# A change to a kernel

A Trainium2 kernel in raw Bass for eight cores. Each change is traced through the code before it is run; then its result is given, and at the end why.

## The inputs

From the reference program:

~~~python
kernel_name = 'mk_adj_preln_d4_adj_r2_ff6ac5'
~~~

The reference program's inputs, by name, type and shape, before any split over the cores:

~~~text
x: float32 [8, 1024, 128]
adj: int32 [1024, 1024]
L0_gnn_Wq: float32 [128, 128]
L0_gnn_bq: float32 [128]
L0_gnn_Wk: float32 [128, 128]
L0_gnn_bk: float32 [128]
L0_gnn_Wv: float32 [128, 128]
L0_gnn_bv: float32 [128]
L0_gnn_Wo: float32 [128, 128]
L0_gnn_bo: float32 [128]
L0_gnn_gamma: float32 [128]
L0_gnn_beta: float32 [128]
L1_gnn_W: float32 [128, 128]
L1_gnn_a: float32 [256, 1]
L2_gnn_W: float32 [128, 128]
L2_gnn_a: float32 [256, 1]
L3_gnn_mlp1_w: float32 [128, 256]
L3_gnn_mlp1_b: float32 [256]
L3_gnn_mlp2_w: float32 [256, 128]
L3_gnn_mlp2_b: float32 [128]
L3_gnn_W_fc: float32 [256, 256]
L3_gnn_a_fc: float32 [512, 1]
L3_gnn_W_hand: float32 [128, 128]
L3_gnn_a_hand: float32 [256, 1]
~~~

## The kernel

This version passes the check below. Parts that the changes do not touch are left out, as marked.

~~~python
import math
from contextlib import ExitStack
import concourse.bass as bass
from concourse import mybir
F32 = mybir.dt.float32
F32R = mybir.dt.float32r
BF16 = mybir.dt.bfloat16
I32 = mybir.dt.int32
ALU = mybir.AluOpType
ACT = mybir.ActivationFunctionType
AX_X = mybir.AxisListType.X
P = 128
N = 1024
F = 128
NT = N // P
PAIRS = NT // 2
PW = 2 * P
HEADS = 4
D = F // HEADS
HALF = 512
HALF_TILES = HALF // P
QC = 4
PIECES = ((0, HALF, 8, 0), (HALF, PW, 4, 8), (HALF + PW, PW, 4, 12))
# ... lines 24 to 29 stand in the diff
AHEAD = 2
WT_RING = 3
CONSTS = 7
NBIAS_AT = 12
# ... lines 34 to 36 left out
W2 = 2 * F
GATS = 3
# ... lines 39 to 45 left out
LOWEST_WEIGHT = math.exp(-2.0 * CLIP)
SCORE_SCALE = 1.0 / math.sqrt(D)
S1, MINUS_S1, STEEP_S1 = F, F + 1, F + 2
FE = F + 3
def layout(widths):
    at, out = 0, {}
# ... lines 52 to 55 left out
FIRST, FIRST_W = layout([("wq", F), ("wk", F), ("wv", F), ("bv", F), ("bq", 1), ("bk", 1)])
LATER, LATER_W = layout(
# ... lines 58 to 66 left out
    def sem(self, name):
        self.sems += 1
        return self.nc.alloc_semaphore(name)
class Norm:
# ... lines 71 to 86 left out
    def vector_stats(self, dve, t):
        dve.wait_ge(self.x_ready, t + 1)
        dve.bn_stats(self.stats[:, t, :], self.x[:, t, :]).then_inc(self.stats_made, 1)
    def vector_mean(self, dve, t):
        dve.wait_ge(self.stats_made, t + 1)
        dve.bn_aggr(self.mv[:, t, :], self.stats[:, t, :]).then_inc(self.mv_made, 1)
    def vector_eps(self, dve, t0, t1):
        dve.wait_ge(self.mv_made, t1)
        dve.tensor_scalar(self.var_eps[:, t0:t1], self.mv[:, t0:t1, 1], LN_EPS, None,
                          ALU.add).then_inc(self.eps_added, t1 - t0)
# ... lines 97 to 106 left out
    def vector_scale(self, dve, t):
        dve.wait_ge(self.rstd_made, t + 1)
        dve.tensor_scalar(self.y[:, t, :], self.x[:, t, :], self.mv[:, t, 0:1], self.rstd[:, t:t + 1],
                          ALU.subtract, ALU.mult).then_inc(self.y_made, 1)
# ... lines 111 to 123 left out
class ZNorm(Norm):
# ... lines 125 to 127 left out
    def vector_stats(self, dve, t):
        self.att.wait_z(dve, t)
        dve.bn_stats(self.stats[:, t, :], self.att.z(t)).then_inc(self.stats_made, 1)
class Gat:
    def __init__(self, c, tag, k, kind, x, x_in, x_out, norm, ps, w, nbias, shared, hT=None, hT_made=None):
        self.k, self.kind, self.x, self.x_in, self.x_out, self.norm = k, kind, x, x_in, x_out, norm
        self.w, self.nbias, self.m = w, nbias, shared
        self.turned, self.acc, self.prep, self.preps, self.own = ps
        self.hT = hT if hT is not None else c.sb(f"{tag}_hT", [P, N])
# ... lines 137 to 143 left out
        self.rden = c.sb(f"{tag}_rden", [P, NT])
        self.s2_done = c.sem(f"{tag}_s2_done")
# ... lines 146 to 151 left out
        self.t_made = c.sem(f"{tag}_t_made")
# ... lines 153 to 156 left out
        self.rden_made = c.sem(f"{tag}_rden_made")
        if kind != "hand":
            self.yT_done = c.sem(f"{tag}_yT_done")
        self.out_made = c.sem(f"{tag}_out_made")
        if kind == "elu":
            self.rest_made = c.sem(f"{tag}_rest_made")
        if kind == "hand":
            self.ev_made = c.sem(f"{tag}_ev_made")
            self.cut_made = c.sem(f"{tag}_cut_made")
            self.exp2_made = c.sem(f"{tag}_exp2_made")
            self.rest_made = c.sem(f"{tag}_rest_made")
            self.sum_made = c.sem(f"{tag}_sum_made")
    def shares(self, p):
        return self.preps <= p < self.own
    def tensor_turn(self, pe, p):
        self.norm.wait_y(pe, 2 * p + 2)
        if self.shares(p):
            pe.wait_ge(self.s2_made, p - self.preps + 1)
        for q in range(2):
            last = pe.transpose(self.prep(p)[0][:, q * P:(q + 1) * P], self.norm.y[:, 2 * p + q, :], self.w["ident"])
        last.then_inc(self.yT_done, 1)
    def scalar_hT(self, act, p):
        act.wait_ge(self.yT_done, p + 1)
        act.activation(self.hT[:, p * PW:(p + 1) * PW], self.prep(p)[0][:, 0:PW], ACT.Relu).then_inc(self.hT_made, 1)
    def tensor_s2(self, pe, p):
        pe.wait_ge(self.hT_made, p + 1)
        if self.shares(p):
# ... lines 184 to 189 stand in the diff
        if self.kind == "hand" and p < self.own:
            pe.wait_ge(self.s2_made, p + 1)
        for q in range(2):
            t = 2 * p + q
            last = pe.matmul(self.prep(p)[1][:, q * FE:(q + 1) * FE], self.hT[:, t * P:(t + 1) * P],
                             self.w["later"][:, LATER[f"W{self.k}"]], start=True, stop=True)
        last.then_inc(self.H_done, 1)
    def tensor_products(self, pe, p):
        self.tensor_s2(pe, p)
        self.tensor_H(pe, p)
    def scalar_s2(self, act, p):
        act.wait_ge(self.s2_done, p + 1)
        act.activation(self.s2row[:, p * PW:(p + 1) * PW], self.prep(p)[0][:, 0:PW], ACT.Copy).then_inc(self.s2_made, 1)
    def scalar_H(self, act, p):
        act.wait_ge(self.H_done, p + 1)
        act.activation(self.H[:, 2 * p:2 * p + 2, :], self.prep(p)[1][:, 0:2 * FE].rearrange("p (t f) -> p t f", t=2),
                       ACT.Copy).then_inc(self.H_made, 1)
    def scalar_products(self, act, p):
        self.scalar_s2(act, p)
        self.scalar_H(act, p)
    def vector_max(self, dve, t):
        if t == 0:
            dve.wait_ge(self.s2_made, PAIRS)
            dve.wait_ge(self.w["nbias_made"], NT)
        if t >= 2:
            dve.wait_ge(self.t_made, t - 1)
        dve.tensor_tensor_reduce(self.m["y"][:, t % 2, :], self.s2row[:], self.nbias[:, t, :], 0.25, LOWEST,
                                 ALU.subtract, ALU.max, self.u[:, t:t + 1]).then_inc(self.y_max, 1)
    def vector_shift(self, dve, t):
        dve.wait_ge(self.y_max, t + 1)
        dve.wait_ge(self.H_made, t // 2 + 1)
        one = slice(t, t + 1)
        dve.scalar_tensor_tensor(out=self.below[:, one], in0=self.u[:, one], scalar=-4.0 * SLOPE,
                                 in1=self.H[:, t, STEEP_S1:STEEP_S1 + 1], op0=ALU.mult,
                                 op1=ALU.add).then_inc(self.below_made, 1)
    def vector_scores(self, dve, t):
        one = slice(t, t + 1)
        if t >= 2:
            dve.wait_ge(self.pr_made, t - 1)
        dve.scalar_tensor_tensor(out=self.m["t"][:, t % 2, :], in0=self.s2row[:],
                                 scalar=self.H[:, t, MINUS_S1:MINUS_S1 + 1], in1=self.m["y"][:, t % 2, :],
                                 op0=ALU.max, op1=ALU.add).then_inc(self.t_made, 1)
# ... lines 232 to 234 left out
    def vector_rden(self, dve, t):
        dve.wait_ge(self.pr_made, t + 1)
        dve.reciprocal(self.rden[:, t:t + 1], self.den[:, t:t + 1]).then_inc(self.rden_made, 1)
    def vector_finish(self, dve, t):
        m = self.m
        if self.kind == "plain":
            dve.wait_ge(self.weighed, t + 1)
            dve.wait_ge(self.rden_made, t + 1)
            dve.scalar_tensor_tensor(out=self.x[:, t, :], in0=self.acc(t), scalar=self.rden[:, t:t + 1],
                                     in1=self.x[:, t, :], op0=ALU.mult, op1=ALU.add).then_inc(self.x_out, 1)
        elif self.kind == "elu":
            dve.wait_ge(self.out_made, t + 1)
            dve.scalar_tensor_tensor(out=m["part"][:, t, :], in0=m["ev"][:, t, :], scalar=1.0, in1=m["rv"][:, t, :],
                                     op0=ALU.min, op1=ALU.add).then_inc(self.rest_made, 1)
# ... lines 249 to 283 stand in the diff
                self.vector_max(dve, t)
                self.vector_shift(dve, t)
                self.vector_scores(dve, t)
            if 1 <= t <= NT:
                self.vector_rden(dve, t - 1)
# ... lines 289 to 292 left out
    def vector_late(self, dve, norm):
# ... lines 294 to 299 left out
        for p in range(PAIRS):
            first, second = 2 * p, 2 * p + 1
            if p == 1:
                self.vector_rden(dve, NT - 1)
            self.vector_out(dve, first)
# ... lines 305 to 310 stand in the diff
                    norm.vector_scale(dve, t)
                self.vector_out(dve, second)
            self.vector_x(dve, second)
            norm.vector_statistics(dve, first, second + 1)
            if 0 < p < PAIRS - 1:
# ... lines 316 to 319 left out
    def vector_out(self, dve, t):
        if self.kind == "elu":
            m = self.m
            dve.wait_ge(self.out_made, t + 1)
            dve.scalar_tensor_tensor(out=m["part"][:, t, :], in0=m["ev"][:, t, :], scalar=1.0, in1=m["rv"][:, t, :],
                                     op0=ALU.min, op1=ALU.add).then_inc(self.rest_made, 1)
    def vector_x(self, dve, t):
        m = self.m
        if self.kind == "elu":
            dve.wait_ge(self.rest_made, t + 1)
            dve.scalar_tensor_tensor(out=self.x[:, t, :], in0=m["part"][:, t, :], scalar=-1.0, in1=self.x[:, t, :],
                                     op0=ALU.add, op1=ALU.add).then_inc(self.x_out, 1)
        else:
            dve.wait_ge(self.out_made, t + 1)
            dve.tensor_tensor(self.x[:, t, :], self.x[:, t, :], m["rv"][:, t, :], ALU.add).then_inc(self.x_out, 1)
    def scalar_exp(self, act, t):
        m = self.m
        act.wait_ge(self.t_made, t + 1)
# ... lines 338 to 347 left out
    def scalar_outs(self, act, t):
        act.wait_ge(self.weighed, t + 1)
        act.wait_ge(self.rden_made, t + 1)
        one = self.rden[:, t:t + 1]
        if self.kind == "plain":
            act.activation(self.m["rv"][:, t, :], self.acc(t), ACT.Copy, scale=one).then_inc(self.out_made, 1)
            return
        exp = act.activation(self.m["ev"][:, t, :], self.acc(t), ACT.Exp, scale=one)
# ... lines 356 to 365 stand in the diff
            if t >= 1:
                self.scalar_evacuate(act, t - 1)
# ... lines 368 to 380 stand in the diff
                self.scalar_exp(act, t)
            if 0 <= t - 1 < NT:
                self.scalar_evacuate(act, t - 1)
            if t < NT:
# ... lines 385 to 390 left out
    def tensor_turned(self, pe, t):
        pe.wait_ge(self.pr_made, t + 1)
        if t == 0:
            pe.wait_ge(self.H_made, PAIRS)
# ... lines 395 to 400 left out
    def tensor_warm(self, pe):
        pe.wait_ge(self.H_made, PAIRS)
        for made, count in ((self.y_max, 1), (self.t_made, 1)):
            pe.wait_ge(made, count)
# ... lines 405 to 410 left out
    def tensor_weigh(self, pe, t):
        pe.wait_ge(self.prT_made, t + 1)
        if t >= 2:
            pe.wait_ge(self.out_made, t - 1)
# ... lines 415 to 418 left out
    def tensor(self, pe, early, late):
        self.tensor_warm(pe)
        for t in range(NT + 7):
            if t < NT:
                self.tensor_turned(pe, t)
            if t == 0:
                self.tensor_fill(pe)
            early(t)
# ... lines 427 to 437 stand in the diff
        self.norm, self.w, self.x_in = norm, w, x_in
        self.yT_ps, self.f1_ps, self.cols_ps, self.o1_ps, self.H_ps, self.acc, self.gT_ps, self.m2_ps = ps
        self.hT = c.sb(f"{tag}_hT", [P, N])
        self.o1T = c.sb(f"{tag}_o1T", [P, 2, N])
        self.H = c.sb(f"{tag}_H", [P, NT, W2 + 3])
# ... lines 443 to 449 left out
        self.rden = c.sb(f"{tag}_rden", [P, NT])
        self.v, self.ev, self.g, self.g2T = shared
        self.o2T = c.sb(f"{tag}_o2T", [P, N])
        self.o2m1 = c.sb(f"{tag}_o2_less_1", [P, NT, F])
# ... lines 454 to 470 left out
        self.rden_made = c.sem(f"{tag}_rden_made")
        self.v_made = c.sem(f"{tag}_v_made")
        self.exp1_made = c.sem(f"{tag}_exp1_made")
        self.cut_made = c.sem(f"{tag}_cut_made")
        self.exp2_made = c.sem(f"{tag}_exp2_made")
        self.g_made = c.sem(f"{tag}_g_made")
        self.gT_done = c.sem(f"{tag}_gT_done")
        self.g2T_made = c.sem(f"{tag}_g2T_made")
        self.m2_done = c.sem(f"{tag}_m2_done")
# ... lines 480 to 485 stand in the diff
            pe.wait_ge(self.o1_made, 2)
        for q in range(2):
            last = pe.transpose(self.yT_ps(p)[:, q * P:(q + 1) * P], self.norm.y[:, 2 * p + q, :], self.w["ident"])
        last.then_inc(self.yT_done, 1)
    def scalar_hT(self, act, p):
        act.wait_ge(self.yT_done, p + 1)
        act.activation(self.hT[:, p * PW:(p + 1) * PW], self.yT_ps(p), ACT.Relu).then_inc(self.hT_made, 1)
# ... lines 493 to 499 left out
    def scalar_o1(self, act, p):
        act.wait_ge(self.o1_done, p + 1)
        b1 = self.w["later"][:, LATER["b1"]]
        for c in range(2):
            act.activation(self.o1T[:, c, p * PW:(p + 1) * PW], self.o1_ps(p)[:, c, :], ACT.Relu,
                           bias=b1[:, c:c + 1]).then_inc(self.o1_made, 1)
    def tensor_cols(self, pe):
        pe.wait_ge(self.x_in, NT - 1)
        pe.wait_ge(self.o1_made, 2 * PAIRS)
# ... lines 509 to 519 left out
    def tensor_H(self, pe, t):
        pe.wait_ge(self.o1_made, 2 * (t // 2) + 2)
        if t in H_AFTER:
            pe.wait_ge(self.H_made, H_AFTER[t])
        if t == 6:
            pe.wait_ge(self.cols_made, 1)
        if t == 7:
            pe.wait_ge(self.x_in, NT)
        at = 0 if t < HALF_TILES else 2
        wfc = self.w["later"][:, LATER["wfc"]].rearrange("p (c n) -> p c n", c=2)
        for c in range(2):
            last = pe.matmul(self.H_ps(t)[:, at:W2 + 2], self.o1T[:, c, t * P:(t + 1) * P], wfc[:, c, at:W2 + 2],
                             start=(c == 0), stop=(c == 1))
        last.then_inc(self.H_done, 1)
    def scalar_H(self, act, t):
        at = 0 if t < HALF_TILES else 2
        act.wait_ge(self.H_done, t + 1)
        act.activation(self.H[:, t, at:W2 + 2], self.H_ps(t)[:, at:W2 + 2], ACT.Copy).then_inc(self.H_made, 1)
    def tensor_f1(self, pe, t0, t1):
        pe.wait_ge(self.H_made, min(t1, HALF_TILES))
# ... lines 540 to 567 left out
    def scalar_factors(self, act):
        act.wait_ge(self.mG_made, 2)
        act.activation(self.E[:], self.H[:, :, 1], ACT.Exp, bias=self.mG[:, 0:1], scale=STEEP).then_inc(self.ED_made, 1)
        act.activation(self.D[:], self.H[:, :, 1], ACT.Exp, bias=self.mG[:, 1:2], scale=SLOPE).then_inc(self.ED_made, 1)
        for k in range(2):
            half = slice(k * HALF, (k + 1) * HALF)
# ... lines 574 to 606 stand in the diff
            if t >= 3:
                self.vector_g2T(dve, t - 1)
            self.vector_cut(dve, t)
# ... lines 610 to 629 stand in the diff
                       bias=self.w["minus1"][:]).then_inc(self.o2_made, 1)
    def scalar(self, act, hand):
        for t in range(NT - 1):
            self.scalar_exp1(act, t)
# ... lines 634 to 636 left out
            if t == 4:
                hand.scalar_s2(act, 0)
                self.scalar_o2(act, 0)
            if t == 5:
                hand.scalar_H(act, 0)
                self.scalar_o2T(act, 1)
# ... lines 643 to 656 stand in the diff
    def tensor_weigh(self, pe, t):
        if t >= 4:
            pe.wait_ge(self.v_made, t - 3)
        if t == 1:
            pe.wait_ge(self.F_made, 2)
        for j in range(NT):
# ... lines 663 to 666 left out
            last = pe.matmul(self.acc(t), self.prT[:, j, t * P:(t + 1) * P], self.H[:, j, 2:W2 + 3], start=(j == 0),
                             stop=(j == NT - 1))
        last.then_inc(self.acc_done, 1)
    def tensor_gT(self, pe, t):
        pe.wait_ge(self.g_made, t + 1)
# ... lines 672 to 679 stand in the diff
            pe.wait_ge(self.o2_made, p)
        w2 = self.w["later"][:, LATER["w2"]].rearrange("p (c n) -> p c n", c=2)
        for c in range(2):
            last = pe.matmul(self.m2_ps(p), w2[:, c, :], self.g2T[:, c, p * PW:(p + 1) * PW], start=(c == 0), stop=(c == 1))
        last.then_inc(self.m2_done, 1)
    def tensor_nat(self, pe, p):
        pe.wait_ge(self.o2T_made, p + 1)
        for q in range(2):
            t = 2 * p + q
            last = pe.transpose(self.m2_ps(p)[:, q * P:(q + 1) * P], self.o2T[:, t * P:(t + 1) * P], self.w["ident"])
        last.then_inc(self.nat_done, 1)
    def tensor(self, pe, hand):
        pe.wait_ge(self.w["ones_made"], 1)
        for t in range(NT):
# ... lines 694 to 703 left out
            if t == 5:
                hand.tensor_H(pe, 0)
                self.tensor_mlp2(pe, 1)
            if t == 6:
                hand.tensor_s2(pe, 1)
# ... lines 709 to 719 stand in the diff
class Jobs:
    def __init__(self):
        self.pre = [("turn", 0, 0), ("q", 0, 0), ("k", 0, 0), ("v", 0, 0), ("turn", 1, 0)]
        self.front = [("k", 1, 0), ("v", 1, 0)]
        self.at = [[] for _ in range(UNITS + 1)]
# ... lines 725 to 745 left out
        first = [6, 0, 1, 4]
        last = [6, 7, 6, 7, 4, 2, 7, 6, 4, 2, 3]
# ... lines 748 to 763 left out
class Attention:
    def __init__(self, c, tmp, tag, x, x_out, norm, y, ps, w, clip_high, adj, first, nbias):
        sb = lambda name, shape, dt=F32: c.sb(f"{tag}_{name}", shape, dt, tmp)
        self.x, self.x_out, self.norm, self.y = x, x_out, norm, y
        self.psum = ps
        self.scores, self.sums = ps[:, 0:4, :], ps[:, 5, :]
        self.w, self.adj, self.first, self.nbias = w, adj, first, nbias
# ... lines 771 to 775 left out
        self.hT = sb("hT", [P, N])
# ... lines 777 to 788 left out
        self.part = sb("part", [P, PARTS, HALF])
# ... lines 790 to 834 left out
    def tensor_job(self, pe, job):
        kind, k, h = job
        i, dst = self.jobs.index[job], self.res(job)
        w, first = self.w, self.first
        cols = slice(k * HALF, (k + 1) * HALF)
# ... lines 840 to 847 left out
        elif kind in "qk":
# ... lines 849 to 856 left out
        elif kind == "setup":
            pe.wait_ge(w["later_here"], 16)
            later = w["later"]
# ... lines 860 to 864 left out
            for c in range(2):
                at = 2 * GATS + 2 * c
# ... lines 867 to 880 left out
        else:
            pe.wait_ge(self.added, ADDS[k])
            start, width, _, _ = PIECES[k]
            for t in range(width // P):
                for s in range(HALF // width):
                    at = s * width + t * P
# ... lines 887 to 890 left out
    def tensor_last_O(self, pe, source):
        self.wait_used(pe, ("R", 3 + source // 2, source % 2))
        rows = self.total[:, 0, :] if source == 0 else self.part[:, part_number(3 + source // 2, source % 2) % PARTS, :]
        for t in range(LAST):
            for s in range(2):
                at = s * PW + t * P
                mm = pe.matmul(self.scores[:, t, 0:F], rows[:, at:at + P], self.w["later"][:, LATER["wo"]],
# ... lines 898 to 902 left out
    def chunks(self, u):
        piece = max(p for p, (_, _, _, unit) in enumerate(PIECES) if unit <= u)
        start, width, _, unit = PIECES[piece]
# ... lines 906 to 925 left out
    def tensor_context(self, pe, u):
        _, width, chunks = self.chunks(u)
# ... lines 928 to 940 left out
        for s, c in enumerate(chunks):
            cols = slice(s * width, (s + 1) * width)
# ... lines 943 to 952 left out
    def tensor(self, pe):
        pe.wait_ge(self.w["ident_made"], 1)
        for made, count in ((0, 3 * WARM), (HALF_TILES, WARM)):
            if made:
                pe.wait_ge(self.norm.stats_made, made)
# ... lines 958 to 987 left out
                if j == ("O", 1, 0):
                    for source in range(2):
                        self.tensor_last_O(pe, source)
                self.tensor_job(pe, j)
# ... lines 992 to 998 stand in the diff
            act.wait_ge(self.qk_done, u + 1)
            if u >= WT_RING:
                act.wait_ge(self.pv_done, u - WT_RING + 1)
            act.activation(self.wt[:, u % WT_RING, 2 * p:2 * p + 2, :], self.scores[:, 2 * p:2 * p + 2, :], ACT.Exp,
                           bias=self.w["minus_clip"][:], scale=SCORE_SCALE).then_inc(self.exp_made, 1)
# ... lines 1004 to 1016 left out
    def scalar_job(self, act, job):
        kind, k, h = job
        if kind in ("turn", "q", "setup", "rows"):
            act.wait_ge(self.work_full, self.jobs.full(job))
        if kind == "turn":
            act.activation(self.hT[:, k * HALF:(k + 1) * HALF], self.res(job),
                           ACT.Relu).then_inc(self.work_used[self.jobs.bank(job)], 1)
        elif kind == "q":
            act.activation(self.qkT["q"][:, k * HALF:(k + 1) * HALF], self.res(job), ACT.Identity,
                           bias=self.first[:, FIRST["bq"]]).then_inc(self.work_used[self.jobs.bank(job)], 1)
# ... lines 1027 to 1034 left out
    def scalar_edge(self, act, c):
        act.wait_ge(self.w["adj_here"][c % ADJ_RING], 16 * (c // ADJ_RING + 1))
        act.activation(self.high_wide[:, c, :], self.adj[:, c % ADJ_RING, 0:HALF], ACT.Identity,
                       bias=self.w["lowest"][:], scale=1.0 - LOWEST_WEIGHT).then_inc(self.wide_made, 1)
    def scalar_hT_bo(self, act):
        act.wait_ge(self.work_full, self.jobs.full(("q", 1, 0)))
        act.wait_ge(self.w["later_here"], 16)
        act.activation(self.hT[:, HALF:N], self.hT[:, HALF:N], ACT.Identity,
                       bias=self.w["later"][:, LATER["boc"]]).then_inc(self.hT_bo, 1)
# ... lines 1044 to 1078 left out
    def vector_edge(self, dve, c):
        dve.wait_ge(self.w["adj_here"][c % ADJ_RING], 16 * (c // ADJ_RING + 1))
        second = self.adj[:, c % ADJ_RING, HALF:N].rearrange("p (q n) -> p q n", q=2)
# ... lines 1082 to 1098 left out
    def vector_job(self, dve, job):
        kind, k, h = job
        if kind in ("turn", "q", "setup", "rows"):
# ... lines 1102 to 1135 left out
        else:
            start, width, _, _ = PIECES[k]
# ... lines 1138 to 1152 left out
    def vector_split(self, dve, g):
        n = GROUPS[g][1]
        cols = self.recT[:, g % 2, :, :].rearrange("p t (h s i) -> p t h s i", h=HEADS, s=2)
# ... lines 1156 to 1171 left out
    def vector_xb(self, dve):
        beta = self.w["later"][:, LATER["beta"]].rearrange("p (o f) -> p o f", o=1).broadcast_to([P, NT, F])
        dve.tensor_tensor(self.xb[:], self.x[:], beta, ALU.add).then_inc(self.xb_made, 1)
# ... lines 1175 to 1182 left out
    def vector_x(self, dve, t):
        dve.wait_ge(self.z_norm.rstd_made, t + 1)
        dve.wait_ge(self.xb_made, 1)
        dve.wait_ge(self.zg_made, t + 1)
        dve.scalar_tensor_tensor(out=self.x[:, t, :], in0=self.hb[:, t, :], scalar=self.z_norm.rstd[:, t:t + 1],
                                 in1=self.xb[:, t, :], op0=ALU.mult, op1=ALU.add).then_inc(self.x_out, 1)
# ... lines 1189 to 1229 left out
                    self.vector_centre(dve, t)
        self.vector_tail(dve, next_norm)
    def vector_tail(self, dve, next_norm):
        z_norm = self.z_norm
# ... lines 1234 to 1239 stand in the diff
        job("R", 3, 1)
# ... lines 1241 to 1247 stand in the diff
        next_norm.vector_minus_mr(dve, 0, HALF_TILES)
        for t in second:
            self.vector_centre(dve, t)
        z_norm.vector_statistics(dve, third[0], NT)
        for t in second:
# ... lines 1253 to 1262 left out
    def gpsimd(self, pool, next_norm):
# ... lines 1264 to 1269 left out
        pool.memset(w["minus1"][:], -1.0).then_inc(self.consts_made, 1)
# ... lines 1271 to 1280 left out
        for i in range(QC):
            pool.tensor_tensor(self.select[:, i, :].rearrange("p (h d) -> p h d", h=HEADS),
                               heads[:, :, 0, i:i + 1].broadcast_to([P, HEADS, D]),
                               heads[:, :, 1, i:i + 1].broadcast_to([P, HEADS, D]), ALU.add).then_inc(self.select_made, 1)
        self.gpsimd_setup(pool)
        second, third = (HALF_TILES, NT - LAST), (NT - LAST, NT)
        for norm, (t0, t1) in ((self.z_norm, (0, HALF_TILES)), (next_norm, (0, HALF_TILES)), (self.z_norm, second),
                               (self.z_norm, third), (next_norm, second), (next_norm, third)):
            norm.gpsimd_rstd(pool, w["minus_half"], t0, t1)
    def gpsimd_setup(self, pool):
        w = self.w
        self.wait_used(pool, ("setup", 0, 0))
        for g in range(GATS):
            wide = w["later"][:, LATER[f"W{g}"]]
            for col, by in ((S1, 1.0), (MINUS_S1, -1.0), (STEEP_S1, STEEP)):
                pool.tensor_scalar(wide[:, col:col + 1], self.setup[:, 2 * g:2 * g + 1], by, 0.0, ALU.mult,
                                   ALU.add).then_inc(w["setup_spread"], 1)
            pool.tensor_copy(w["s2_wide"][:, g, :], self.setup[:, 2 * g + 1:2 * g + 2].broadcast_to([P, P])
                             ).then_inc(w["setup_spread"], 1)
        wfc = w["later"][:, LATER["wfc"]].rearrange("p (c n) -> p c n", c=2)
        for c in range(2):
            at = 2 * GATS + 2 * c
            pool.tensor_copy(wfc[:, c, 0:2], self.setup[:, at:at + 2]).then_inc(w["setup_spread"], 1)
    SETUP_STEPS = 4 * GATS + 2
def program(nc, x_in, adj_in, adjT_in, first_in, later_in, out):
    with ExitStack() as ctx:
# ... lines 1307 to 1309 left out
        later = c.sb("later", [P, LATER_W])
        ident = c.sb("ident", [P, P])
        clip_high = c.sb("clip_high", [P, NT, N])
        nbias = c.sb("nbias", [P, NT, N], BF16)
        bounds = c.sb("bounds", [P, 3])
        w = {"later": later, "ident_t": ident, "ident": ident[:], "s2_wide": c.sb("s2_wide", [P, GATS, P]),
             "minus1": c.sb("minus1", [P, 1]), "far": bounds[:, 0:1],
             "minus_clip": bounds[:, 1:2], "lowest": bounds[:, 2:3],
             "minus_half": c.sb("minus_half", [P, NT])}
# ... lines 1319 to 1324 left out
        x1, x2, x3, x4 = (c.sem(f"x{k}_ready") for k in (1, 2, 3, 4))
        x_loaded = c.sem("x_loaded")
        psum = ctx.enter_context(nc.psum_tensor("psum", [P, 8, HALF], F32))
        norm0 = Norm(c, "ln0", x, y, x_loaded)
        norm1 = Norm(c, "ln1", x, y, x1, by_act=NT - LAST)
        norm2 = Norm(c, "ln2", x, y, x2)
        norm3 = Norm(c, "ln3", x, y, x3)
        turned = lambda t: psum[:, 2 * (t % 2):2 * (t % 2) + 2, :].rearrange("p a n -> p (a n)")
        shared = {}
        def gat_ps(*preps, last=None):
            own = PAIRS if last is None else PAIRS - 1
            prep = lambda p: [psum[:, bank, :] for bank in (last if p >= own else preps[p % len(preps)])]
            return turned, lambda t: psum[:, 4 + t % 2, 0:F], prep, len(preps), own
        gat1 = Gat(c, "gat1", 0, "elu", x, x1, x2, norm1, gat_ps((4, 5), (2, 3)), w, nbias, shared)
        with ExitStack() as tmp:
            first = c.sb("first", [P, FIRST_W], F32, tmp)
# ... lines 1341 to 1347 stand in the diff
                 lambda p: two(psum[:, (6, 0, 1, 6)[p], :]),
                 lambda t: psum[:, (7, 2, 3, 7, 2, 3, 4, 5)[t], 0:W2 + 2],
                 lambda t: psum[:, t % 4, 0:W2 + 1], lambda t: two(psum[:, 4 + t % 2, 0:PW]),
                 lambda p: psum[:, (6, 6, 6, 0)[p], 0:PW])
        fc = Fc(c, "fc", x3, norm3, fc_ps, w, clip_high, (None, None, None, None))
        hand = Gat(c, "hand", 2, "hand", x, x3, x4, None, gat_ps((7, 7), last=(1, 2)), w, nbias, shared, fc.o2T, fc.o2T_made)
# ... lines 1354 to 1357 left out
        fc.v, fc.ev, fc.g = (c.sb(f"fc_{n}", [P, 3, W2]) for n in ("v", "ev", "g"))
        fc.g2T = c.sb("fc_g2T", [P, 2, N])
# ... lines 1360 to 1362 left out
        def _(sp):
# ... lines 1364 to 1368 left out
            sp.dma_start(first[:], first_in).then_inc(w["first_here"], 16)
            for k in range(2):
                sp.wait_ge(x_here[k], 16)
                sp.sem_inc(x_loaded, HALF_TILES)
                if k == 0:
                    for t in range(ADJ_RING):
                        load_adj(adjT_in, t)
                    sp.dma_start(later[:], later_in).then_inc(w["later_here"], 16)
# ... lines 1377 to 1390 left out
            sp.wait_ge(stored, 16 * PAIRS)
        @block.gpsimd
        def _(pool):
            att.gpsimd(pool, norm1)
            pool.wait_ge(x1, NT)
            pool.memset(fc.H[:, :, W2 + 2:W2 + 3], 1.0).then_inc(w["ones_made"], 1)
            for t in range(0, NT, 2):
                norm2.gpsimd_rstd(pool, w["minus_half"], t, t + 2)
# ... lines 1399 to 1407 stand in the diff
                def before(i):
                    if 0 <= i - 1 < NT:
                        norm.vector_stats(dve, i - 1)
                    if EAGER <= i - 1 < NT:
                        norm.vector_mean(dve, i - 1)
# ... lines 1413 to 1416 left out
                def after(i):
# ... lines 1418 to 1421 left out
                    if 0 <= i - 1 < EAGER:
                        norm.vector_eps(dve, i - 1, i)
                return before, after
            att.vector(dve, norm1)
# ... lines 1426 to 1432 stand in the diff
        @block.scalar
        def _(act):
            def gat_early(nxt):
                def early(t):
# ... lines 1437 to 1446 stand in the diff
                    fc.scalar_hT(act, 0)
                if t == NT + 1:
                    fc.scalar_o1(act, 0)
            att.scalar(act, norm1)
# ... lines 1451 to 1478 left out
        def _(pe):
            def gat_early(nxt):
                def early(t):
                    if t == NT:
                        nxt.tensor_turn(pe, 0)
                return early
# ... lines 1485 to 1494 stand in the diff
                    fc.tensor_turn(pe, 0)
            def fc_late(t):
                if t == NT:
                    fc.tensor_o1(pe, 0)
            att.tensor(pe)
            pe.wait_ge(att.ctx_out, UNITS)
            pe.wait_ge(att.sums_out, len(GROUPS))
            att.wait_used(pe, ("O", 1, 0))
# ... lines 1503 to 1513 stand in the diff
                gat1.tensor_s2(pe, p)
            for p in range(2, PAIRS):
                gat1.tensor_H(pe, p)
            gat1.tensor(pe, gat_early(gat2), gat_late(gat2))
# ... lines 1518 to 1530 left out
def kernel(**inputs):
# ... lines 1532 to 1537 left out
    def cols(v):
# ... lines 1539 to 1541 left out
    def side_by_side(parts, where, width):
        block = np.zeros((P, width), np.float32)
        for name, a in parts.items():
            at = where[name]
# ... lines 1546 to 1549 left out
    first = side_by_side({"wq": L0("Wq").T, "wk": L0("Wk").T, "wv": L0("Wv").T, "bv": rows(L0("bv")), "bq": cols(L0("bq")),
# ... lines 1551 to 1563 left out
    later = side_by_side(parts, LATER, LATER_W)
# ... lines 1565 to 1572 left out
~~~

## The check

Each version is built for the chip and then run in the instruction-level simulator with its race detector on. The run must end, and the outputs must be finite and agree with the reference within bounds. A version can fail by a data race, a semaphore race, a deadlock, NaN or inf, wrong values, a read of memory that it has not written, or a refusal by the build. The simulator fills memory that was never written with NaN and refuses most reads of bytes that still belong to an earlier tile.

## Change 1, to the kernel above

~~~diff
--- before.py
+++ after.py
@@ -24,6 +24,7 @@
 UNITS = 16
 GROUPS = ((0, 4), (4, 4), (8, 4), (12, 2), (14, 2))
 LAST = 2
+X_EARLY = 3
 ADJ_RING = 4
 PARTS = 4
 WARM = 8
@@ -184,6 +185,13 @@
             pe.wait_ge(self.H_made, p - self.preps + 1)
         pe.matmul(self.prep(p)[0][:, 0:PW], self.w["s2_wide"][:, self.k, :], self.hT[:, p * PW:(p + 1) * PW], start=True,
                   stop=True).then_inc(self.s2_done, 1)
+    def tensor_last_s2(self, pe, q, half_made):
+        p, at = PAIRS - 1, q * P
+        pe.wait_ge(half_made, 1 if q == 0 else PAIRS)
+        mm = pe.matmul(self.prep(p)[0][:, at:at + P], self.w["s2_wide"][:, self.k, :],
+                       self.hT[:, p * PW + at:p * PW + at + P], start=True, stop=True)
+        if q == 1:
+            mm.then_inc(self.s2_done, 1)
     def tensor_H(self, pe, p):
         if self.shares(p):
             pe.wait_ge(self.H_made, p - self.preps + 1)
@@ -249,35 +257,51 @@
             dve.wait_ge(self.rest_made, t + 1)
             dve.scalar_tensor_tensor(out=self.x[:, t, :], in0=m["part"][:, t, :], scalar=-1.0, in1=self.x[:, t, :],
                                      op0=ALU.add, op1=ALU.add).then_inc(self.x_out, 1)
-        else:
-            dve.wait_ge(self.exp2_made, t + 1)
-            dve.wait_ge(self.rest_made, t + 1)
-            dve.tensor_tensor(m["part"][:, t, :], m["part"][:, t, :], m["ev"][:, t, :],
-                              ALU.add).then_inc(self.sum_made, 1)
-            dve.wait_ge(self.sum_made, t + 1)
-            dve.scalar_tensor_tensor(out=self.x[:, t, :], in0=m["part"][:, t, :], scalar=0.0, in1=self.x[:, t, :],
-                                     op0=ALU.max, op1=ALU.add).then_inc(self.x_out, 1)
-    def vector_cut(self, dve, t):
-        dve.wait_ge(self.ev_made, t + 1)
-        dve.tensor_scalar(self.m["ev"][:, t, :], self.m["ev"][:, t, :], 1.0, None, ALU.min).then_inc(self.cut_made, 1)
-    def vector_hand(self, dve):
+    def vector_cut(self, dve, t0, t1):
+        dve.wait_ge(self.ev_made, t1)
+        ev = self.m["ev"][:, t0:t1, :]
+        dve.tensor_scalar(ev, ev, 1.0, None, ALU.min).then_inc(self.cut_made, t1 - t0)
+    def vector_rest(self, dve, t0, t1, less, less_made):
+        dve.wait_ge(self.out_made, t1)
+        dve.wait_ge(less_made, (t1 + 1) // 2)
+        dve.tensor_tensor(self.m["part"][:, t0:t1, :], self.m["rv"][:, t0:t1, :], less[:, t0:t1, :],
+                          ALU.add).then_inc(self.rest_made, t1 - t0)
+    def vector_sum(self, dve, t0, t1):
+        part = self.m["part"][:, t0:t1, :]
+        dve.wait_ge(self.exp2_made, t1)
+        dve.wait_ge(self.rest_made, t1)
+        dve.tensor_tensor(part, part, self.m["ev"][:, t0:t1, :], ALU.add).then_inc(self.sum_made, t1 - t0)
+    def vector_last_x(self, dve, t0, t1):
+        x = self.x[:, t0:t1, :]
+        dve.wait_ge(self.sum_made, t1)
+        dve.scalar_tensor_tensor(out=x, in0=self.m["part"][:, t0:t1, :], scalar=0.0, in1=x, op0=ALU.max,
+                                 op1=ALU.add).then_inc(self.x_out, t1 - t0)
+    def vector_hand(self, dve, less, less_made):
         for t in range(NT):
             self.vector_max(dve, t)
             self.vector_shift(dve, t)
             self.vector_scores(dve, t)
             if t >= 1:
                 self.vector_rden(dve, t - 1)
-        for t in range(NT - 2):
-            if t == NT - 3:
-                self.vector_rden(dve, NT - 1)
-            self.vector_cut(dve, t)
-        for t in range(3):
-            self.vector_finish(dve, t)
-        self.vector_cut(dve, NT - 2)
-        for t in range(3, NT - 1):
-            self.vector_finish(dve, t)
-        self.vector_cut(dve, NT - 1)
-        self.vector_finish(dve, NT - 1)
+        rest = lambda t0, t1: self.vector_rest(dve, t0, t1, less, less_made)
+        (a0, a1), (b0, b1) = THREES
+        self.vector_cut(dve, a0, a1)
+        rest(a0, a1)
+        self.vector_rden(dve, NT - 1)
+        self.vector_cut(dve, b0, b1)
+        rest(b0, b1)
+        self.vector_sum(dve, a0, a1)
+        self.vector_last_x(dve, a0, a1)
+        self.vector_cut(dve, NT - 2, NT - 1)
+        self.vector_sum(dve, b0, b1)
+        rest(NT - 2, NT - 1)
+        self.vector_last_x(dve, b0, b1)
+        self.vector_cut(dve, NT - 1, NT)
+        self.vector_sum(dve, NT - 2, NT - 1)
+        self.vector_last_x(dve, NT - 2, NT - 1)
+        rest(NT - 1, NT)
+        self.vector_sum(dve, NT - 1, NT)
+        self.vector_last_x(dve, NT - 1, NT)
     def vector(self, dve, before, after):
         for t in range(NT + 6):
             if t < NT:
@@ -305,6 +329,18 @@
             if p < PAIRS - 1:
                 self.vector_out(dve, second)
                 self.vector_x(dve, first)
+            elif self.kind == "elu":
+                self.vector_x(dve, first)
+                norm.vector_stats(dve, first)
+                norm.vector_mean(dve, first)
+                self.vector_out(dve, second)
+                self.vector_x(dve, second)
+                norm.vector_stats(dve, second)
+                norm.vector_mean(dve, second)
+                norm.vector_eps(dve, first, second + 1)
+                for t in (first - 2, first - 1):
+                    norm.vector_scale(dve, t)
+                break
             else:
                 self.vector_x(dve, first)
                 for t in (first - 2, first - 1):
@@ -356,10 +392,10 @@
         if self.kind == "hand":
             exp.then_inc(self.ev_made, 1)
         act.activation(self.m["rv"][:, t, :], self.acc(t), ACT.Relu, scale=one).then_inc(self.out_made, 1)
-    def scalar_exp2(self, act, t):
-        act.wait_ge(self.cut_made, t + 1)
-        ev = self.m["ev"][:, t, :]
-        act.activation(ev, ev, ACT.Exp, bias=self.w["minus1"][:]).then_inc(self.exp2_made, 1)
+    def scalar_exp2(self, act, t0, t1):
+        act.wait_ge(self.cut_made, t1)
+        ev = self.m["ev"][:, t0:t1, :]
+        act.activation(ev, ev, ACT.Exp, bias=self.w["minus1"][:]).then_inc(self.exp2_made, t1 - t0)
     def scalar_hand(self, act):
         for t in range(NT):
             self.scalar_exp(act, t)
@@ -368,13 +404,12 @@
             if t >= 2:
                 self.scalar_outs(act, t - 2)
         self.scalar_evacuate(act, NT - 1)
-        for t in range(3):
-            self.scalar_exp2(act, t)
+        for t0, t1 in THREES:
+            self.scalar_exp2(act, t0, t1)
         self.scalar_outs(act, NT - 2)
-        for t in range(3, NT - 1):
-            self.scalar_exp2(act, t)
+        self.scalar_exp2(act, NT - 2, NT - 1)
         self.scalar_outs(act, NT - 1)
-        self.scalar_exp2(act, NT - 1)
+        self.scalar_exp2(act, NT - 1, NT)
     def scalar(self, act, early, late):
         for t in range(NT + 7):
             if t < NT:
@@ -427,11 +462,7 @@
             if 0 <= t - 1 < NT:
                 self.tensor_weigh(pe, t - 1)
             late(t)
-    def gpsimd_rest(self, pool, t, less, less_made, made):
-        pool.wait_ge(self.out_made, t + 1)
-        pool.wait_ge(less_made, made)
-        pool.tensor_tensor(self.m["part"][:, t, :], self.m["rv"][:, t, :], less[:, t, :],
-                           ALU.add).then_inc(self.rest_made, 1)
+THREES = ((0, 3), (3, 6))
 H_AFTER = {3: 1, 4: 2, 5: 3}
 class Fc:
     def __init__(self, c, tag, x_in, norm, ps, w, big, shared):
@@ -480,6 +511,7 @@
         self.o2T_made = c.sem(f"{tag}_o2T_made")
         self.nat_done = c.sem(f"{tag}_nat_done")
         self.o2_made = c.sem(f"{tag}_o2_made")
+        self.o2T_half = c.sem(f"{tag}_o2T_half")
     def tensor_turn(self, pe, p):
         pe.wait_ge(self.norm.y_made, 2 * p + 2)
         if p == 3:
@@ -574,33 +606,38 @@
             act.wait_ge(self.f1_done, k + 1)
             act.activation(self.F_row[:, half], self.f1_ps[:, half], ACT.Exp, bias=self.mG[:, 0:1],
                            scale=-STEEP).then_inc(self.F_made, 1)
-    def vector_v(self, dve, t):
-        acc = self.acc(t)
+    def vector_rden(self, dve, t):
         dve.wait_ge(self.acc_done, t + 1)
-        dve.reciprocal(self.rden[:, t:t + 1], acc[:, W2:W2 + 1]).then_inc(self.rden_made, 1)
+        dve.reciprocal(self.rden[:, t:t + 1], self.acc(t)[:, W2:W2 + 1]).then_inc(self.rden_made, 1)
+    def vector_v(self, dve, t, c=None):
+        cols = slice(0, W2) if c is None else slice(c * P, (c + 1) * P)
         dve.wait_ge(self.rden_made, t + 1)
         if t >= 3:
             dve.wait_ge(self.g_made, t - 2)
-        dve.tensor_scalar(self.v[:, t % 3, :], acc[:, 0:W2], self.rden[:, t:t + 1], None,
+        dve.tensor_scalar(self.v[:, t % 3, cols], self.acc(t)[:, cols], self.rden[:, t:t + 1], None,
                           ALU.mult).then_inc(self.v_made, 1)
-    def vector_cut(self, dve, t):
-        dve.wait_ge(self.exp1_made, t + 1)
-        ev = self.ev[:, t % 3, :]
+    def vector_cut(self, dve, t, c=None):
+        cols = slice(0, W2) if c is None else slice(c * P, (c + 1) * P)
+        dve.wait_ge(self.exp1_made, t + (c or 0) + 1)
+        ev = self.ev[:, t % 3, cols]
         dve.tensor_scalar(ev, ev, 1.0, None, ALU.min).then_inc(self.cut_made, 1)
-    def vector_g(self, dve, t):
-        dve.wait_ge(self.exp2_made, t + 1)
+    def vector_g(self, dve, t, c=None):
+        cols = slice(0, W2) if c is None else slice(c * P, (c + 1) * P)
+        dve.wait_ge(self.exp2_made, t + (c or 0) + 1)
         if t >= 3:
             dve.wait_ge(self.gT_done, t - 2)
-        dve.scalar_tensor_tensor(out=self.g[:, t % 3, :], in0=self.v[:, t % 3, :], scalar=0.0,
-                                 in1=self.ev[:, t % 3, :], op0=ALU.max, op1=ALU.add).then_inc(self.g_made, 1)
-    def vector_g2T(self, dve, t):
-        dve.wait_ge(self.gT_done, t + 1)
-        dve.scalar_tensor_tensor(out=self.g2T[:, :, t * P:(t + 1) * P], in0=self.gT_ps(t), scalar=-1.0,
-                                 in1=self.o1T[:, :, t * P:(t + 1) * P], op0=ALU.add,
+        dve.scalar_tensor_tensor(out=self.g[:, t % 3, cols], in0=self.v[:, t % 3, cols], scalar=0.0,
+                                 in1=self.ev[:, t % 3, cols], op0=ALU.max, op1=ALU.add).then_inc(self.g_made, 1)
+    def vector_g2T(self, dve, t, c=None):
+        both = slice(0, 2) if c is None else slice(c, c + 1)
+        dve.wait_ge(self.gT_done, t + (c or 0) + 1)
+        dve.scalar_tensor_tensor(out=self.g2T[:, both, t * P:(t + 1) * P], in0=self.gT_ps(t)[:, both, :], scalar=-1.0,
+                                 in1=self.o1T[:, both, t * P:(t + 1) * P], op0=ALU.add,
                                  op1=ALU.add).then_inc(self.g2T_made, 1)
     def vector(self, dve):
         self.vector_factors(dve)
-        for t in range(NT):
+        for t in range(NT - 1):
+            self.vector_rden(dve, t)
             self.vector_v(dve, t)
             if t == 2:
                 self.vector_g2T(dve, 0)
@@ -610,20 +647,40 @@
             if t == 2:
                 self.vector_g2T(dve, 1)
             self.vector_g(dve, t)
-        self.vector_g2T(dve, NT - 1)
-    def scalar_exp1(self, act, t):
-        act.wait_ge(self.v_made, t + 1)
+        self.vector_last(dve)
+    def vector_last(self, dve):
+        last = NT - 1
+        self.vector_rden(dve, last)
+        for c in range(2):
+            self.vector_v(dve, last, c)
+        self.vector_g2T(dve, last - 1)
+        for c in range(2):
+            self.vector_cut(dve, last, c)
+        for c in range(2):
+            self.vector_g(dve, last, c)
+        for c in range(2):
+            self.vector_g2T(dve, last, c)
+    def scalar_exp1(self, act, t, c=None):
+        cols = slice(0, W2) if c is None else slice(c * P, (c + 1) * P)
+        act.wait_ge(self.v_made, t + (c or 0) + 1)
         if t >= 3:
             act.wait_ge(self.g_made, t - 2)
-        act.activation(self.ev[:, t % 3, :], self.v[:, t % 3, :], ACT.Exp).then_inc(self.exp1_made, 1)
-    def scalar_exp2(self, act, t):
-        act.wait_ge(self.cut_made, t + 1)
-        ev = self.ev[:, t % 3, :]
+        act.activation(self.ev[:, t % 3, cols], self.v[:, t % 3, cols], ACT.Exp).then_inc(self.exp1_made, 1)
+    def scalar_exp2(self, act, t, c=None):
+        cols = slice(0, W2) if c is None else slice(c * P, (c + 1) * P)
+        act.wait_ge(self.cut_made, t + (c or 0) + 1)
+        ev = self.ev[:, t % 3, cols]
         act.activation(ev, ev, ACT.Exp, bias=self.w["minus1"][:]).then_inc(self.exp2_made, 1)
     def scalar_o2T(self, act, p):
         act.wait_ge(self.m2_done, p + 1)
         act.activation(self.o2T[:, p * PW:(p + 1) * PW], self.m2_ps(p), ACT.Relu,
                        bias=self.w["later"][:, LATER["b2"]]).then_inc(self.o2T_made, 1)
+    def scalar_last_o2T(self, act, q):
+        p, at = PAIRS - 1, q * P
+        act.wait_ge(self.m2_done, p + q + 1)
+        out = act.activation(self.o2T[:, p * PW + at:p * PW + at + P], self.m2_ps(p)[:, at:at + P], ACT.Relu,
+                             bias=self.w["later"][:, LATER["b2"]])
+        out.then_inc(self.o2T_half if q == 0 else self.o2T_made, 1)
     def scalar_o2(self, act, p):
         act.wait_ge(self.nat_done, p + 1)
         act.activation(self.o2m1[:, 2 * p:2 * p + 2, :], self.m2_ps(p).rearrange("p (t f) -> p t f", t=2), ACT.Identity,
@@ -643,14 +700,17 @@
             if t == 6:
                 hand.scalar_s2(act, 1)
                 self.scalar_o2(act, 1)
-        self.scalar_exp1(act, NT - 1)
+        for c in range(2):
+            self.scalar_exp1(act, NT - 1, c)
+        for c in range(2):
+            self.scalar_exp2(act, NT - 1, c)
         hand.scalar_H(act, 1)
-        self.scalar_exp2(act, NT - 1)
         self.scalar_o2T(act, 2)
+        self.scalar_last_o2T(act, 0)
         hand.scalar_s2(act, 2)
-        self.scalar_o2T(act, 3)
+        self.scalar_last_o2T(act, 1)
+        hand.scalar_s2(act, 3)
         self.scalar_o2(act, 2)
-        hand.scalar_s2(act, 3)
         hand.scalar_H(act, 2)
         self.scalar_o2(act, 3)
         hand.scalar_H(act, 3)
@@ -672,8 +732,19 @@
         if t >= 2:
             pe.wait_ge(self.g2T_made, t - 1)
         for c in range(2):
-            last = pe.transpose(self.gT_ps(t)[:, c, :], self.g[:, t % 3, c * P:(c + 1) * P], self.w["ident"])
-        last.then_inc(self.gT_done, 1)
+            if t == NT - 1:
+                pe.wait_ge(self.g_made, t + c + 1)
+            one = pe.transpose(self.gT_ps(t)[:, c, :], self.g[:, t % 3, c * P:(c + 1) * P], self.w["ident"])
+            if c == 1 or t == NT - 1:
+                one.then_inc(self.gT_done, 1)
+    def tensor_last_mlp2(self, pe, q):
+        p, at = PAIRS - 1, q * P
+        w2 = self.w["later"][:, LATER["w2"]].rearrange("p (c n) -> p c n", c=2)
+        for c in range(2):
+            pe.wait_ge(self.g2T_made, NT - 1 if q == 0 else NT + c)
+            last = pe.matmul(self.m2_ps(p)[:, at:at + P], w2[:, c, :], self.g2T[:, c, p * PW + at:p * PW + at + P],
+                             start=(c == 0), stop=(c == 1))
+        last.then_inc(self.m2_done, 1)
     def tensor_mlp2(self, pe, p):
         pe.wait_ge(self.g2T_made, 2 * p + 2)
         if 1 <= p < PAIRS - 1:
@@ -709,11 +780,13 @@
                 self.tensor_nat(pe, 1)
         hand.tensor_H(pe, 1)
         self.tensor_mlp2(pe, 2)
+        self.tensor_last_mlp2(pe, 0)
         self.tensor_gT(pe, NT - 1)
         hand.tensor_s2(pe, 2)
-        self.tensor_mlp2(pe, 3)
+        self.tensor_last_mlp2(pe, 1)
+        hand.tensor_last_s2(pe, 0, self.o2T_half)
         self.tensor_nat(pe, 2)
-        hand.tensor_s2(pe, 3)
+        hand.tensor_last_s2(pe, 1, self.o2T_made)
         hand.tensor_H(pe, 2)
         self.tensor_nat(pe, 3)
         hand.tensor_H(pe, 3)
@@ -992,7 +1065,7 @@
         for source in range(2, 4):
             self.tensor_last_O(pe, source)
         self.wait_used(pe, ("rows", 4, 0))
-        for _ in range(WARM):
+        for _ in range(2 * WARM):
             pe.transpose(self.psum[:, 7, 0:P], self.w["ident"], self.w["ident"])
     def scalar_exp(self, act, u):
         for p in range(2):
@@ -1234,6 +1307,8 @@
         second, third = range(HALF_TILES, HALF_TILES + LAST), range(NT - LAST, NT)
         job = lambda *j: self.vector_job(dve, j)
         self.vector_add(dve, 2, 2)
+        for t in range(X_EARLY):
+            self.vector_x(dve, t)
         job("sumsT", 4, 0)
         job("R", 2, 3)
         job("R", 3, 0)
@@ -1241,7 +1316,7 @@
         job("R", 4, 0)
         self.vector_add(dve, 2, 3)
         job("R", 4, 1)
-        for t in range(HALF_TILES):
+        for t in range(X_EARLY, HALF_TILES):
             self.vector_x(dve, t)
         next_norm.vector_statistics(dve, 0, HALF_TILES)
         z_norm.vector_statistics(dve, second[0], second[-1] + 1)
@@ -1341,7 +1416,7 @@
             adj = c.sb("adj", [P, ADJ_RING, N], I32, tmp)
             att = Attention(c, tmp, "att", x, x1, norm0, y,
                             psum, w, clip_high, adj, first, nbias)
-        gat2 = Gat(c, "gat2", 1, "plain", x, x2, x3, norm2, gat_ps((6, 7), last=(0, 1)), w, nbias, shared)
+        gat2 = Gat(c, "gat2", 1, "plain", x, x2, x3, norm2, gat_ps((6, 7), (0, 1), (2, 3), (4, 5)), w, nbias, shared)
         two = lambda ap: ap.rearrange("p (c n) -> p c n", c=2)
         fc_ps = (lambda p: psum[:, (6, 0, 1, 6)[p], 0:PW], psum[:, 0:2, :].rearrange("p a n -> p (a n)"),
                  psum[:, 4, 0:2 * HALF_TILES].rearrange("p (t k) -> p t k", k=2),
@@ -1399,9 +1474,6 @@
             for t in range(0, NT, 2):
                 norm3.gpsimd_rstd(pool, w["minus_half"], t, t + 2)
             fc.gpsimd_G(pool)
-            pool.wait_ge(hand.t_made, NT)
-            for t in range(NT):
-                hand.gpsimd_rest(pool, t, fc.o2m1, fc.o2_made, t // 2 + 1)
         @block.vector
         def _(dve):
             def norm_behind(norm):
@@ -1426,7 +1498,7 @@
             gat1.vector_late(dve, norm2)
             gat2.vector_late(dve, norm3)
             fc.vector(dve)
-            hand.vector_hand(dve)
+            hand.vector_hand(dve, fc.o2m1, fc.o2_made)
         def pair_at(t, lag):
             p = (t - lag) // 2
             return p if 0 <= p < PAIRS and (t - lag) % 2 == 0 else None
@@ -1437,10 +1509,13 @@
                     if t == NT:
                         nxt.scalar_hT(act, 0)
                     if t == NT + 1:
-                        nxt.scalar_products(act, 0)
-                        for p in range(1, PAIRS):
-                            nxt.scalar_hT(act, p)
-                            nxt.scalar_products(act, p)
+                        for p in range(PAIRS):
+                            nxt.scalar_s2(act, p)
+                            if p == PAIRS - 2:
+                                nxt.scalar_hT(act, p + 1)
+                            nxt.scalar_H(act, p)
+                            if p < PAIRS - 2:
+                                nxt.scalar_hT(act, p + 1)
                 return early
             def fc_early(t):
                 if t == NT:
@@ -1485,10 +1560,13 @@
             def gat_late(nxt):
                 def late(t):
                     if t == NT:
-                        nxt.tensor_products(pe, 0)
-                        for p in range(1, PAIRS):
-                            nxt.tensor_turn(pe, p)
-                            nxt.tensor_products(pe, p)
+                        for p in range(PAIRS):
+                            nxt.tensor_s2(pe, p)
+                            if p == PAIRS - 2:
+                                nxt.tensor_turn(pe, p + 1)
+                            nxt.tensor_H(pe, p)
+                            if p < PAIRS - 2:
+                                nxt.tensor_turn(pe, p + 1)
                 return late
             def fc_early(t):
                 if t == NT:
@@ -1503,11 +1581,11 @@
             pe.wait_ge(w["setup_spread"], Attention.SETUP_STEPS)
             for p in range(2):
                 gat1.tensor_turn(pe, p)
+                for _ in range(WARM // 2):
+                    pe.transpose(psum[:, 7, 0:P], w["ident"], w["ident"])
                 gat1.tensor_s2(pe, p)
             for p in range(2):
                 gat1.tensor_H(pe, p)
-            for _ in range(WARM):
-                pe.transpose(psum[:, 7, 0:P], w["ident"], w["ident"])
             for p in range(2, PAIRS):
                 gat1.tensor_turn(pe, p)
             for p in range(2, PAIRS):
~~~

### Trace

1. Hunks in order.
- `X_EARLY = 3`; a new `tensor_last_s2` splits hand's last s2 product into column halves.
- Hand's finish: cut, rest, sum and x run over tile ranges from `THREES`, and rest moves from GPSIMD to VectorE.
- `vector_late` gets an "elu" branch for the last pair, ending in `break`.
- `scalar_exp2` takes ranges; the semaphore `o2T_half` is added.
- Fc tile 7 is split by `c` through v, exp1, cut, exp2, g, gT and g2T; the last mlp2 and o2T are split by tile `q`.
- More warm transposes go to bank 7; `vector_x` for tiles 0..2 is issued earlier in attention.
- gat2 preps become banks (6,7),(0,1),(2,3),(4,5); its early and late orders change.

2. gat2 banks. `own` is 4 and `preps` is 4, so `shares(p)` is never true. Pair 1 turns into bank 0. PE has already issued `tensor_weigh(7)`, which waits `prT_made` 8, so `turned(6)` in banks 0,1 and `turned(7)` in 2,3 are evacuated. Pair 3 uses bank 4, where `acc(6)` was. `norm.wait_y(pe, 8)` needs x2 at 8, hence `rest_made` 8 and `out_made` 8, so the readers of banks 4 and 5 are finished. On reuse, `tensor_turned(0)` waits `H_made` 4, and its `pr_made` follows scores that need `s2_made` 4. Closed.

3. gat2 order. PE: s2(0), H(0), turn(1); s2(1), H(1), turn(2); s2(2), turn(3), H(2); s2(3), H(3). ACT: s2(0), H(0), hT(1); s2(1), H(1), hT(2); s2(2), hT(3), H(2); s2(3), H(3). The sequences match, so there is no cycle between PE and ACT.

4. `vector_late`, pair 3, elu: x(6), stats, mean, out(7), x(7), stats, mean, eps(6,8), scale 4, 5. Each read has its wait: `x_ready` t+1, `stats_made` t+1, `mv_made` 8. Whether tiles 6 and 7 are scaled after the loop lies in lines 316 to 319, left out.

5. Hand ranges. Cut (0,3) waits `ev_made` 3 and adds 3; exp2 (0,3) waits `cut_made` 3. Cut (3,6) waits `ev_made` 6, from `outs(5)`, issued before any exp2. ACT then issues exp2(3,6), outs(6), exp2(6), outs(7), exp2(7). VectorE's cut(6) needs `outs(6)`, which needs exp2(3,6), which needs `cut_made` 6, already issued. `rest` waits `o2_made` (t1+1)//2: 2, 3, 4, 4, the right pairs. The removed GPSIMD waits are replaced by `out_made` t1 and `less_made`. No cycle.

6. Fc counts for tile 7. `v_made`, `exp1_made`, `cut_made`, `exp2_made`, `g_made` and `gT_done` each reach 7 after tile 6, then 8 for c=0 and 9 for c=1. Waits are `t + (c or 0) + 1`, giving 8 and 9. Slot 7%3 = 1 held tile 4; v waits `g_made` 5. The counts agree. `m2_done` goes 3, 4, 5 and `scalar_last_o2T` waits 4, 5.

7. Banks within the tile 7 split. `gT_ps(7)` is `two(psum[:, 5, 0:PW])`: c=0 fills columns 0..127 and c=1 columns 128..255, both in bank 5. PE waits `g_made` 8, transposes c=0, increments `gT_done` to 8, waits `g_made` 9, transposes c=1. VectorE issues g(7,0), g(7,1), g2T(7,0), g2T(7,1). `g2T(7,0)` waits only `gT_done` 8 and reads `gT_ps(7)[:, 0:1, :]` in bank 5. Does anything hold it until the c=1 transpose has completed? That would need `gT_done` 9, waited only by g2T(7,1), or a later PE increment, and VectorE waits for none before this read. Does PE wait for that read before c=1? It waits `g_made` 9, made by g(7,1), which precedes the read, and its other wait is `g2T_made` 6. So completion of g(7,1) releases the transpose while VectorE goes on to g2T(7,0), with all 128 partitions on both sides. The Trainium skill's page "PSUM — Partial Sum Buffer" states that a TensorE write and a VectorE read in the same bank and quadrant at once raise a collision even at disjoint columns. The bytes differ but the bank is the same. Before the change `gT_done` came only after both transposes, so this overlap is new.

8. The same question for the split mlp2. `m2_ps(3)` is bank 0, columns 0:256. PE writes 0:128 in `tensor_last_mlp2(0)`, adds `m2_done` 4, then runs gT(7), s2(2) and `tensor_last_mlp2(1)` into 128:256. ACT's `scalar_last_o2T(0)` waits `m2_done` 4 and reads 0:128. PE before q=1 waits `H_made` 2, hand's `hT_made` 3 (this is `o2T_made` from o2T(2)) and `g2T_made` 8 and 9. ACT issues last_o2T(0) after o2T(2), so none of these waits covers it; `o2T_half` is awaited only later in `tensor_last_s2`. This is a second unordered same-bank pair, PE write against ACT read.

9. Accumulation bits: the q=1 `start=True` clears bits in bank 0, but the q=0 group has already ended, so values stay right. `tensor_last_s2` writes bank 1 in halves, read by `scalar_s2(3)` only after both; `acc(5)` there was read before `g2T_made` 7. Closed.

10. Remaining places. Removing the `rden` computation from `vector_v` leaves `vector_rden` before each call. Warm transposes write bank 7, while gat1's first preps are banks 4,5 and 2,3. Early `vector_x` for tiles 0..2 waits `rstd_made`, `xb_made` and `zg_made`; the producer of `zg_made` is left out, so nothing is concluded.

11. Weighing. No cycle, count error or unwritten read appears in the printed lines. What remains are two pairs sharing a PSUM bank with no ordering, bank 5 (PE against VectorE) and bank 0 (PE against ACT). The bank 5 pair is the stronger, because one completion releases the write just as the read is next on its queue. Their bytes are disjoint, so a byte-only comparison would let them through, which leaves some room for a pass. With bank conflicts counted, the forecast is a data race at the tile 7 split.

Verdict before the run: it fails with a data race (chance of passing: 36 in 100).

### Result

The version failed with a data race.

~~~text
PsumBankConflict: PSUM bank conflict (core 0): DVE READ(psum) and the earlier PE WRITE(psum) both use PSUM bank 5, partitions 0-31, and nothing orders them: the earlier instruction is PE instruction #921 and engine DVE is only synchronized with PE instructions through #920.
Prior Instruction I-3083 :  PE Matmult wait:S[fc_g_made]>=9 out=[dt.float32@psum_set+2688:[[4096, 128], [1, 128]]] in=[dt.float32@ident_set:[[128, 128], [1, 128]], dt.float32@fc_g_set+384:[[768, 128], [1, 128]]] start_tensor_calc=True stop_tensor_calc=True is_transpose=True tile_size=(128, 128) tile_position=(0, 0)  update:S[fc_gT_done]++1
Current Instruction I-1075 : DVE TensorScalarPtr wait:S[fc_gT_done]>=8 out=[dt.float32@fc_g2T_set+896:[[2048, 128], [1, 128]]] in=[dt.float32@psum_set+2560:[[4096, 128], [1, 128]], -1, dt.float32@fc_o1T_set+896:[[2048, 128], [1, 128]]] op0=AluOpType.add reverse0=False op1=AluOpType.add reverse1=False apply_transpose=False is_tensor_scalar_addr=False is_scalar_tensor_tensor=True is_tensor_tensor_scan=False negate_second_output=False  update:S[fc_g2T_made]++1
~~~

## Trying a fix

Step 7 found this: Prior I-3083, waiting fc_g_made 9, is the c=1 transpose at psum offset 2688; Current I-1075, waiting fc_gT_done 8, reads offset 2560, both in bank 5. Separate banks preserve the split. Step 8's bank 0 pair needs an o2T_half wait.

~~~diff
--- before.py
+++ after.py
@@ -632,5 +632,6 @@
         both = slice(0, 2) if c is None else slice(c, c + 1)
         dve.wait_ge(self.gT_done, t + (c or 0) + 1)
-        dve.scalar_tensor_tensor(out=self.g2T[:, both, t * P:(t + 1) * P], in0=self.gT_ps(t)[:, both, :], scalar=-1.0,
+        turned = self.gT_ps(t - (c or 0))
+        dve.scalar_tensor_tensor(out=self.g2T[:, both, t * P:(t + 1) * P], in0=turned[:, both, :], scalar=-1.0,
                                  in1=self.o1T[:, both, t * P:(t + 1) * P], op0=ALU.add,
                                  op1=ALU.add).then_inc(self.g2T_made, 1)
@@ -735,8 +736,11 @@
             if t == NT - 1:
                 pe.wait_ge(self.g_made, t + c + 1)
-            one = pe.transpose(self.gT_ps(t)[:, c, :], self.g[:, t % 3, c * P:(c + 1) * P], self.w["ident"])
+            turned = self.gT_ps(t - c if t == NT - 1 else t)
+            one = pe.transpose(turned[:, c, :], self.g[:, t % 3, c * P:(c + 1) * P], self.w["ident"])
             if c == 1 or t == NT - 1:
                 one.then_inc(self.gT_done, 1)
     def tensor_last_mlp2(self, pe, q):
+        if q == 1:
+            pe.wait_ge(self.o2T_half, 1)
         p, at = PAIRS - 1, q * P
         w2 = self.w["later"][:, LATER["w2"]].rearrange("p (c n) -> p c n", c=2)
~~~

The c=1 transpose moves to bank 4, whose last reader, g2T(6), is covered by PE's earlier wait for g2T_made 7. The q=1 matmul now follows ACT's bank 0 read; that read needs only m2_done 4, already issued, so no cycle forms. No count changes. The remaining risk is hand's finish, which runs after the reported instruction and touches shared buffers whose layout is left out; it looks ordered, so a pass is likely. Chance of passing: 84 in 100.

The patched version passed the check.

The pass confirms that the patched version has no unordered pair left that the check reports; it was not run on a chip. Separate banks for the two tile 7 transposes cure the reported fault and keep its overlap. The `o2T_half` wait orders step 8's bank 0 pair, giving up the overlap of the second mlp2 half with ScalarE's read of the first. No run tested that hunk alone.

## Why change 1 failed

The message itself states the rule: two engines' accesses to one PSUM bank and partitions need an order. The skill page "PSUM — Partial Sum Buffer" gives the same rule for the chip, even at disjoint columns.

Before the change `last.then_inc(self.gT_done, 1)` followed both transposes, so VectorE's read of bank 5 came after both.

By that page a chip would be harmed if the two overlap: an error notification and wrong elements in the read (not run).

The trace in hindsight. The forecast was right, and by the reported pair. Step 7 decided it, and its counts and banks hold on a recount. The result settles the doubt in step 11 whether a byte-only comparison would let the pair through: the checker compares banks.

Step 8's second pair is not in the message. The printed waits support it: hand's `H_made` 2, `hT_made` 3 and `g2T_made` 8 and 9 do not cover `scalar_last_o2T` with q=0. The patched version orders this pair with `pe.wait_ge(self.o2T_half, 1)`, but no run reported it. Steps 4 and 10 left points open on lines left out.

To carry over. When one completion count is split so that a reader may start on half of a PSUM tile, check whether the other half's matmul or transpose writes the same bank in the same 32-partition quadrants, and find the wait that keeps it from the read, even where the columns are disjoint.
